# A change to a kernel

A Trainium2 kernel in raw Bass. Each change is traced through the code before it is run; then its result is given, and at the end why.

## The inputs

The reference program's inputs, by name, type and shape:

~~~text
x: float32 [64, 64, 128]
ctx_1024: float32 [64, 64, 128]
mask_BxS2_ik1: int32 [64, 64]
L0_attn_W_qkv: float32 [384, 128]
L0_attn_W_proj: float32 [128, 128]
L0_xattn_Wq: float32 [128, 128]
L0_xattn_bq: float32 [128]
L0_xattn_Wk: float32 [128, 128]
L0_xattn_bk: float32 [128]
L0_xattn_Wv: float32 [128, 128]
L0_xattn_bv: float32 [128]
L0_xattn_Wo: float32 [128, 128]
L0_xattn_bo: float32 [128]
L0_xattn_temperature: float32 [16, 1, 1]
L0_ffn_router_w: float32 [8, 128]
L0_ffn_router_b: float32 [8]
L0_ffn_gate_w: float32 [8, 512, 128]
L0_ffn_up_w: float32 [8, 512, 128]
L0_ffn_down_w: float32 [8, 128, 512]
L1_attn_Wq: float32 [128, 1024]
L1_attn_Wk: float32 [128, 1024]
L1_attn_Wv: float32 [128, 1024]
L1_attn_Wo: float32 [1024, 128]
L1_attn_bo: float32 [128]
L1_ffn_clip_x: float32 [1]
L1_ffn_clip_down: float32 [1]
L1_ffn_w_gate: float32 [352, 128]
L1_ffn_w_up: float32 [352, 128]
L1_ffn_w_down: float32 [128, 352]
~~~

## The kernel

This version passes the check below. Parts that the changes do not touch are left out, as marked.

~~~python
from contextlib import ExitStack
import numpy as np
import concourse.bass as bass
from concourse import mybir
P = 128
B, T, C = 64, 64, 128
NU = B * T // P
H = 16
D0 = C // H
EPS = 1e-5
NEG = -1e30
F32 = mybir.dt.float32
# ... lines 13 to 17 left out
AX = mybir.AxisListType
# ... lines 19 to 34 left out
    for blk in range(n_blocks - 3, n_blocks):
# ... lines 36 to 43 left out
    for blk in range(n_blocks - 3, n_blocks):
# ... lines 45 to 65 left out
    for blk in range(n_blocks):
# ... lines 67 to 70 left out
    for blk in range(2):
# ... lines 72 to 75 left out
    for blk in range(n_blocks - 2, n_blocks):
        step(blk, blk % 2, prev=True, nxt=n_blocks - 1 - blk)
    epilogue()
def narrow_attention_phase(nc, k):
    UB = 4
    NB = NU // UB
    ALL = 2 * NB
    BB = 2 * UB
    TOK = UB * P
# ... lines 85 to 90 left out
    with ExitStack() as ctx:
        def sb(name, shape, dt=F32):
            return ctx.enter_context(nc.sbuf_tensor(f"n_{name}", shape, dt))
        def ps(name, shape):
            return ctx.enter_context(nc.psum_tensor(f"n_{name}_ps", shape, F32))
        def sem(name):
            return nc.alloc_semaphore(f"n_{name}")
# ... lines 98 to 134 left out
        G_ps = ps("G", [P, 512])
# ... lines 136 to 233 left out
        def _(sp):
# ... lines 235 to 271 left out
            for q in kept:
                sp.wait_ge(q, NB // 2 * 16)
# ... lines 274 to 325 left out
        def _(pe):
# ... lines 327 to 331 left out
            def project_k(nb, p, rel):
# ... lines 333 to 337 left out
                nc.tensor.matmul(G_ps[:], wk[cross][:], src, start=True, stop=True).then_inc(k_ps, 1)
            def project_q(nb):
                pe.wait_ge(kT_ready, nb + 1)
                nc.tensor.matmul(G_ps[:], wq[is_cross(nb)][:], xnT[:], start=True, stop=True).then_inc(q_ps, 1)
# ... lines 342 to 492 left out
        def _(act):
            def evacuate_xT(nb):
# ... lines 495 to 497 left out
                nc.scalar.activation(xnT[:], G_ps[:], ACT.Copy).then_inc(xnT_ready, 1)
            def evacuate_k(nb):
# ... lines 500 to 502 left out
                if is_cross(nb):
                    nc.scalar.activation(KT[:], G_ps[:], ACT.Identity, bias=bk[:, 0:1]).then_inc(kT_ready, 1)
                else:
                    nc.scalar.activation(KT[:], G_ps[:], ACT.Copy).then_inc(kT_ready, 1)
            def evacuate_q(nb, p):
# ... lines 508 to 515 left out
                else:
                    nc.scalar.activation(QT[:, p, :], G_ps[:], ACT.Copy).then_inc(qT_ready, 1)
            def evacuate_v(nb, p):
# ... lines 519 to 521 left out
                for r in range(2):
                    half = slice(64 * r, 64 * r + 64)
# ... lines 524 to 526 left out
            def evacuate_oT(blk):
# ... lines 528 to 530 left out
                nc.scalar.activation(OT[:], G_ps[:], ACT.Copy).then_inc(oT_ready, 1)
            def normalise2(nb):
# ... lines 533 to 537 left out
                for u in range(UB):
                    last = nc.scalar.activation(xn2[:, i % 2, u, :], k.X[:, i * UB + u, :], ACT.Identity,
                                                bias=centre2[:, u:u + 1], scale=rstd2[:, u:u + 1])
                last.then_inc(xn2_ready, 1)
            def evacuate_x2T(nb, bank):
# ... lines 543 to 546 left out
                nc.scalar.activation(x2T[:], bank, ACT.Copy).then_inc(x2T_ready, 1)
            def keep_logits(nb, bank):
                i = nb - NB
                act.wait_ge(l_ps, i + 1)
                nc.scalar.activation(k.LG[:, i * UB:(i + 1) * UB, :], bank[:, 0:UB * NE].rearrange("p (u e) -> p u e", e=NE),
                                     ACT.Copy).then_inc(l_ready, 1)
            def exponentials(blk, u):
                act.wait_ge(d_ready, blk * UB + u + 1)
                nc.scalar.activation(E[:, u % 2, :], E[:, u % 2, :], ACT.Exp,
                                     scale=1.0 if is_cross(blk) else float(D0) ** -0.5).then_inc(e_ready, 1)
            def evacuate_e(blk, u):
# ... lines 558 to 561 left out
                nc.scalar.activation(ET[:, u % 2, :], ET_ps[:], ACT.Copy).then_inc(et_ready, 1)
            def prologue():
# ... lines 564 to 570 left out
                for dst, staged, _ in narrowed[0:2]:
                    nc.scalar.activation(dst[:], staged[:], ACT.Copy).then_inc(causal_ready, 1)
# ... lines 573 to 582 left out
            def step(blk, p, prev, nxt):
                cross = is_cross(blk)
                routed = cross and blk >= NB + 2
                for u in range(UB):
                    if isinstance(blk, int) and blk == NB - 2 and u == 1:
                        act.wait_ge(bias_ps, 1)
                        nc.scalar.activation(bias_row[:], PV_ps[:, 0:C], ACT.Copy).then_inc(bias_ready, 1)
# ... lines 590 to 622 left out
        def _(dve):
            def statistics(nb):
# ... lines 625 to 636 left out
                nc.vector.tensor_scalar(var_eps[:], mv[:, :, 1], EPS, None, ALU.add).then_inc(var_ready, 1)
# ... lines 638 to 645 left out
            def subtract_max(blk, u):
# ... lines 647 to 649 left out
                nc.vector.tensor_reduce(row_max[:, u % 2, :], src, AX.X, ALU.max).then_inc(max_done, 1)
# ... lines 651 to 656 left out
            def normalise_o(blk, u, p):
# ... lines 658 to 664 left out
                nc.vector.tensor_tensor(O[:, p, u, :].rearrange("p (j r e) -> p j r e", j=PAIRS, r=2),
                                        pv[:, :, 0:2 * D0].rearrange("p j (r e) -> p j r e", r=2),
                                        rsum[:].rearrange("p (j r) -> p j r", r=2).unsqueeze(3)
                                        .broadcast_to([P, PAIRS, 2, D0]), ALU.mult).then_inc(o_ready, 1)
# ... lines 669 to 675 left out
            def statistics2(nb):
# ... lines 677 to 686 left out
                nc.vector.tensor_scalar(var2_eps[:], mv2[:, :, 1], EPS, None, ALU.add).then_inc(var2_ready, 1)
            def centres2(nb):
# ... lines 689 to 692 left out
                nc.vector.scalar_tensor_tensor(out=centre2[:], in0=mv2[:, :, 0], scalar=-1.0, in1=rstd2[:],
                                               op0=ALU.mult, op1=ALU.mult).then_inc(centre2_ready, 1)
            def add_residual(blk):
# ... lines 696 to 699 left out
                nc.vector.tensor_tensor(x, G_ps[:].rearrange("p (u c) -> p u c", u=UB), x, ALU.add).then_inc(x_done, 1)
            def query_tables():
# ... lines 702 to 704 left out
                nc.vector.tensor_scalar(qscale[:], temp[:], float(D0) ** -0.5, None, ALU.mult).then_inc(q_tables, 1)
                dve.wait_ge(q_tables, 2)
                nc.vector.tensor_scalar(qbias[:], bq[:], qscale[:, 0:1], None, ALU.mult).then_inc(q_tables, 1)
# ... lines 708 to 748 left out
    def sb(name, shape, dt=F32):
        return ctx.enter_context(nc.sbuf_tensor(f"a1_{name}", shape, dt))
# ... lines 751 to 772 left out
    def sb(name, shape, dt=F32):
        return ctx.enter_context(nc.sbuf_tensor(f"m0_{name}", shape, dt))
# ... lines 775 to 797 left out
def plan_phase(nc, k):
# ... lines 799 to 805 left out
    with ExitStack() as ctx:
        def sb(name, shape, dt=F32):
            return ctx.enter_context(nc.sbuf_tensor(f"p_{name}", shape, dt))
        def ps(name):
            return ctx.enter_context(nc.psum_tensor(f"p_{name}_ps", [P, 512], F32))
        def sem(name):
            return nc.alloc_semaphore(f"p_{name}")
# ... lines 813 to 887 left out
        def _(dve):
# ... lines 889 to 909 left out
            tt(chosen[:, 0:N].rearrange("p (u e) -> p u e", e=NE), hot[:, 0], hot[:, 1], ALU.add).then_inc(chosen_ready, 1)
# ... lines 911 to 924 left out
            ts(base_rows[:], base[:], float(P), None, ALU.mult).then_inc(chain, 1)
# ... lines 926 to 929 left out
            nc.vector.tensor_reduce(expert_col[:], past[:], AX.X, ALU.add).then_inc(column_ready, 1)
# ... lines 931 to 940 left out
            def hot_ones(i, u, q, wait_for):
                if wait_for is not None:
                    dve.wait_ge(placed, wait_for)
                ts(row_hot[:, q], row_no[:], row_f[:, i, bass.ds(u, 1)], None, ALU.is_equal)
                ts(tile_hot[:, q], tile_no[:], tile_f[:, i, bass.ds(u, 1)], token_no[:, 0, bass.ds(u, 1)],
                   ALU.is_equal, ALU.mult).then_inc(hot_ready, 1)
# ... lines 947 to 956 left out
def expert_phase(nc, k):
# ... lines 958 to 963 left out
    with ExitStack() as ctx:
        def sb(name, shape, dt=F32):
            return ctx.enter_context(nc.sbuf_tensor(f"e_{name}", shape, dt))
        def ps(name):
            return ctx.enter_context(nc.psum_tensor(f"e_{name}_ps", [P, 512], F32))
        def sem(name):
            return nc.alloc_semaphore(f"e_{name}")
# ... lines 971 to 979 left out
        G_ps = [ps(f"G{i}") for i in range(2)]
        U_ps = [ps(f"U{i}") for i in range(2)]
# ... lines 982 to 988 left out
        silu_ready = sem("silu_ready")
# ... lines 990 to 992 left out
        y_ready = sem("y_ready")
        stored = [sem("stored0"), sem("stored1")]
# ... lines 995 to 1007 left out
        def _(sp):
            def body(t, j, left):
                p = j % 2
                wait_here(sp, y_ready, t + 1, passed)
                sp.dma_start(k.slot_out[bass.ds(t * P, P), :], y[:, p, :]).then_inc(stored[p], 16)
                if isinstance(t, int) and t == Q - 1:
                    for dst, name in k.wide_constants:
                        sp.dma_start(dst[:], k.d[name]).then_inc(k.wide_in, 16)
            tiles(sp, body)
            for p, q in enumerate(stored):
                sp.wait_ge(q, (NT + 1 - p) // 2 * 16)
        @block.scalar
        def _(act):
            def fetch(t, p):
# ... lines 1022 to 1025 left out
                nc.scalar.activation(up_here[:, p, :], up_w[:, bass.ds(e * F, F)], ACT.Copy).then_inc(w_here, 1)
# ... lines 1027 to 1029 left out
            def body(t, j, left):
# ... lines 1031 to 1034 left out
                nc.scalar.activation(silu[:, p, :], G_ps[p][:], ACT.Silu).then_inc(silu_ready, 1)
# ... lines 1036 to 1038 left out
            for nb in range(2):
                nc.scalar.activation(k.where[:, nb], k.slots[:, :, nb * 2:nb * 2 + 2], ACT.Copy).then_inc(k.where_ready, 1)
        @block.tensor
        def _(pe):
# ... lines 1043 to 1060 left out
            def down(t, j, e):
                p = j % 2
                pe.wait_ge(hT_ready, t + 1)
                if later(t, 2):
                    pe.wait_ge(y_ready, t - 1)
                for c in range(FC):
                    mm = nc.tensor.matmul(Y_ps[p][:, 0:C], hT[:, p, c * P:(c + 1) * P], down_w[:, bass.ds(e * F + c * C, C)],
                                          start=(c == 0), stop=(c == FC - 1))
                mm.then_inc(y_done, 1)
# ... lines 1070 to 1084 left out
        def _(dve):
# ... lines 1086 to 1090 left out
            def output(t, p):
                dve.wait_ge(y_done, t + 1)
                if later(t, 2):
                    dve.wait_ge(stored[p], (t // 2) * 16)
                nc.vector.tensor_copy(y[:, p, :], Y_ps[p][:, 0:C]).then_inc(y_ready, 1)
# ... lines 1096 to 1099 left out
            def body(t, j, left):
# ... lines 1101 to 1105 left out
                dve.wait_ge(silu_ready, t + 1)
# ... lines 1107 to 1109 left out
                nc.vector.tensor_tensor(hT[:, p, :], U_ps[p][:], silu[:, p, :], ALU.mult).then_inc(hT_ready, 1)
# ... lines 1111 to 1122 left out
def wide_attention_phase(nc, k):
    UB = 2
    NB = NU // UB
    BB = 2 * UB
    TOK = UB * P
    D1 = 64
    G = H // 4
# ... lines 1130 to 1134 left out
    with ExitStack() as ctx:
        def sb(name, shape, dt=F32):
            return ctx.enter_context(nc.sbuf_tensor(f"{n}_{name}", shape, dt))
        def ps(name, shape):
            return ctx.enter_context(nc.psum_tensor(f"{n}_{name}_ps", shape, F32))
        def sem(name):
            return nc.alloc_semaphore(f"{n}_{name}")
# ... lines 1142 to 1168 left out
        S_ps = ps("S", [P, GH, 512])
        setup = sem("setup")
# ... lines 1171 to 1210 left out
        def _(pool):
# ... lines 1212 to 1249 left out
            def prologue():
                nc.gpsimd.memset(minus_half[:], -0.5).then_inc(setup, 1)
# ... lines 1252 to 1254 left out
                pool.wait_ge(setup, 1)
# ... lines 1256 to 1282 left out
        def _(pe):
# ... lines 1284 to 1320 left out
            def scores(blk, g):
# ... lines 1322 to 1328 left out
                for h in range(GH):
                    half = slice(64 * (h % 2), 64 * (h % 2) + 64)
# ... lines 1331 to 1411 left out
        def _(act):
            def normalise(nb):
# ... lines 1414 to 1416 left out
                for u in range(UB):
                    last = nc.scalar.activation(xn[:, u, :], k.X[:, nb * UB + u, :], ACT.Identity,
                                                bias=centre[:, u:u + 1], scale=rstd[:, u:u + 1])
                last.then_inc(xn_ready, 1)
            def keep_xT(nb):
# ... lines 1422 to 1424 left out
                nc.scalar.activation(xnT_v[:], xnT[:], ACT.Copy).then_inc(xnT_v_ready, 1)
# ... lines 1426 to 1433 left out
            def evacuate_v(blk, g):
# ... lines 1435 to 1438 left out
                nc.scalar.activation(V[:, g % 2].rearrange("p b e -> p (b e)"), V_ps, ACT.Copy).then_inc(v_ready, 1)
            def exponentials(blk, g):
                act.wait_ge(d_ready, blk * G + g + 1)
                nc.scalar.activation(E[:, g % 2, :], E[:, g % 2, :], ACT.Exp, scale=SCALE).then_inc(e_ready, 1)
            def evacuate_e(blk, g):
# ... lines 1444 to 1447 left out
                nc.scalar.activation(ET[:, g % 2, :], KE_ps[:], ACT.Copy).then_inc(et_ready, 1)
            def evacuate_o(blk, g):
# ... lines 1450 to 1453 left out
                nc.scalar.activation(OT[:, g % 2].rearrange("p u j t -> p u (j t)"), VQ_ps[:, :, 0:2 * P], ACT.Copy)\
                    .then_inc(ot_ready, 1)
            def slots_of(nb, p):
# ... lines 1457 to 1459 left out
                nc.scalar.activation(where[:, p], k.slots[:, :, bass.ds(nb * UB, UB)], ACT.Copy).then_inc(where_ready, 1)
# ... lines 1461 to 1487 left out
        def _(dve):
            def combine(nb, i, p):
# ... lines 1490 to 1492 left out
                for u in range(UB):
                    x = k.X[:, nb * UB + u, :]
                    last = nc.vector.scalar_tensor_tensor(out=x, in0=expert_rows[:, p, i, u, :],
                                                          scalar=k.gates[:, i, bass.ds(nb * UB + u, 1)], in1=x,
                                                          op0=ALU.mult, op1=ALU.add)
                last.then_inc(combined, 1)
            def statistics(nb):
                wait_here(dve, combined, nb * 2 + 2, passed)
                for u in range(UB):
                    last = nc.vector.bn_stats(stats[:, u, :], k.X[:, nb * UB + u, :])
# ... lines 1503 to 1508 left out
                nc.vector.tensor_scalar(var_eps[:], mv[:, :, 1], EPS, None, ALU.add).then_inc(var_ready, 1)
            def centres(nb):
# ... lines 1511 to 1513 left out
                nc.vector.scalar_tensor_tensor(out=centre[:], in0=mv[:, :, 0], scalar=-1.0, in1=rstd[:],
                                               op0=ALU.mult, op1=ALU.mult).then_inc(centre_ready, 1)
            def products(bank, dst):
                src = bank.rearrange("p (r t) -> p r t", t=T)
                for i, table in enumerate((cos, sin)):
                    last = nc.vector.tensor_tensor(dst[:, i].rearrange("p a (b t) -> p (a b) t", t=T), src,
                                                   table[:].unsqueeze(1).broadcast_to([P, 2 * BB, T]), ALU.mult)
# ... lines 1521 to 1533 left out
            def subtract_max(blk, g):
# ... lines 1535 to 1538 left out
                nc.vector.tensor_reduce(top, src, AX.X, ALU.max).then_inc(max_ready, 1)
# ... lines 1540 to 1542 left out
                nc.vector.tensor_tensor(E[:, g % 2, :].rearrange("p (h u t) -> p h u t", u=UB, t=T), src,
                                        top.unsqueeze(3).broadcast_to([P, GH, UB, T]), ALU.subtract).then_inc(d_ready, 1)
            def reciprocals(blk, g):
                n_ = blk * G + g
                dve.wait_ge(e_ready, n_ + 1)
                nc.vector.tensor_reduce(row_sum[:, g % 2, :], E[:, g % 2, :].rearrange("p (j t) -> p j t", t=T), AX.X, ALU.add)\
# ... lines 1549 to 1553 left out
            def add_residual(blk):
                dve.wait_ge(x_biased, blk + 1)
                dve.wait_ge(y_ps, (blk + 1) * G)
                x = k.X[:, bass.ds(blk * UB, UB), :]
                nc.vector.tensor_tensor(x, Y_ps[:, 0:TOK].rearrange("p (u c) -> p u c", u=UB), x, ALU.add)\
# ... lines 1559 to 1597 left out
MAGIC = 1.5 * 2.0 ** 23
QMAX = 127.0
def tail_phase(nc, k):
    UB = 4
    NB = NU // UB
    BB = 2 * UB
    TOK = UB * P
    I = k.d["L1_ffn_w_down"].shape[1]
    NC = (I + P - 1) // P
    ROWS = [min(P, I - c * P) for c in range(NC)]
    LAST = ROWS[-1]
# ... lines 1609 to 1611 left out
    with ExitStack() as ctx:
        def sb(name, shape, dt=F32):
            return ctx.enter_context(nc.sbuf_tensor(f"{n}_{name}", shape, dt))
        def ps(name, shape, dt=F32):
            return ctx.enter_context(nc.psum_tensor(f"{n}_{name}_ps", shape, dt))
        def sem(name):
            return nc.alloc_semaphore(f"{n}_{name}")
        ctxT = sb("ctxT", [P, AHEAD, TOK])
# ... lines 1620 to 1629 left out
        xnT = sb("xnT", [P, 2, TOK])
# ... lines 1631 to 1635 left out
        ET = sb("ET", [T, TOK])
# ... lines 1637 to 1641 left out
        wT = sb("wT", [P, 2, NC * P], BF16)
# ... lines 1643 to 1650 left out
        h_max = sb("h_max", [P, NB * NC])
        all_max = sb("all_max", [P, 4])
        scale = sb("scale", [P, 2])
        inv = sb("inv", [P, 2])
        gu_scale = sb("gu_scale", [P, 2 * NC])
        out_scale = sb("out_scale", [P, 1])
        out_row = sb("out_row", [P, C])
        tx = sb("tx", [P, 2, TOK])
        xq = sb("xq", [P, 2, TOK], BF16)
# ... lines 1660 to 1666 stand in the diff
        xT_ps = ps("xT", [P, 512])
        S_ps = [ps(f"S{i}", [P, 512]) for i in range(2)]
        ET_ps = ps("ET", [P, 512])
        PV_ps = [ps(f"PV{i}", [P, 512]) for i in range(2)]
        T_ps = [ps(f"T{i}", [P, 1024], BF16) for i in range(2)]
        G_ps = S_ps
        U_ps = [ET_ps, PV_ps[0]]
        D_ps = [xT_ps, PV_ps[1]]
# ... lines 1675 to 1677 left out
        setup = sem("setup")
# ... lines 1679 to 1718 left out
        g_ps = sem("g_ps")
        u_ps = sem("u_ps")
        silu_ready = sem("silu_ready")
        h_done = sem("h_done")
# ... lines 1723 to 1728 stand in the diff
        d_ps = sem("d_ps")
        y_scaled = sem("y_scaled")
        y_ready = sem("y_ready")
        stored = [sem("stored0"), sem("stored1")]
        N_WEIGHTS = 2 * NC + 2
        out_d = k.out.rearrange("(u r) t d -> (r t) u d", r=2)
        block = ctx.enter_context(nc.Block())
        def units(blk):
            return slice(blk * UB, (blk + 1) * UB)
        @block.sync
        def _(sp):
            def load_ctx(nb):
                p = nb % AHEAD
                if nb >= AHEAD:
                    sp.wait_ge(pv_ps, nb - AHEAD + 1)
                sp.dma_start(ctxT[:, p, :], d["ctxT"][:, nb * TOK:(nb + 1) * TOK]).then_inc(ctx_in[p], 16)
                sp.dma_start(ctxK[:, p, :, :], d["ctxK"][:, nb * BB:(nb + 1) * BB, :]).then_inc(ctx_in[p], 16)
            sp.dma_start(mask[:], d["mask"]).then_inc(mask_in, 16)
            load_ctx(0)
            for w, name in zip(w_rows, ("L1_ffn_w_gate", "L1_ffn_w_up")):
                for c in range(NC):
                    sp.dma_start(w[0:ROWS[c], c, :], d[name][c * P:c * P + ROWS[c], :]).then_inc(w_in, 16)
            sp.dma_start(w_down[:], d["L1_ffn_w_down"]).then_inc(w_in, 16)
# ... lines 1752 to 1763 stand in the diff
                pool.wait_ge(var_ready[s], nb + 1)
                if nb >= 1:
                    pool.wait_ge(xn_ready if s == 0 else XN_ready, nb)
                nc.gpsimd.tensor_tensor(rstd[s][:], var_eps[s][:], minus_half[:], ALU.pow).then_inc(rstd_ready[s], 1)
            def normalise_e(nb):
                pool.wait_ge(rsum_ready, nb + 1)
                e = E[:, nb % 2]
                nc.gpsimd.tensor_tensor(e, e, rsum[:, nb % 2, :].unsqueeze(2).broadcast_to([P, UB, T]), ALU.mult)\
                    .then_inc(en_ready, 1)
            def normalise(nb):
                pool.wait_ge(centre_ready[1], nb + 1)
                for u in range(UB):
                    last = nc.gpsimd.tensor_scalar(XN[:, nb * UB + u, :], k.X[:, nb * UB + u, :], rstd[1][:, u:u + 1],
                                                   centre[1][:, u:u + 1], ALU.mult, ALU.add)
                last.then_inc(XN_ready, 1)
            def quantise_x(blk):
                if blk >= 2:
                    pool.wait_ge(xq_ready, blk - 1)
                t = tx[:, blk % 2, :]
                nc.gpsimd.tensor_scalar(t, XN[:, units(blk), :].rearrange("p u c -> p (u c)"), inv[:, 0:1], MAGIC,
                                        ALU.mult, ALU.add).then_inc(tx_ready, 1)
                if blk >= 2:
# ... lines 1786 to 1797 stand in the diff
            power(0, 0)
            pool.wait_ge(rstd_ready[0], 1)
            for g, w in enumerate(w_rows):
                nc.gpsimd.memset(w[LAST:P, NC - 1, :], 1.0).then_inc(setup, 1)
# ... lines 1802 to 1809 stand in the diff
            for blk in range(NB):
                if blk >= 2:
                    normalise(blk - 2)
                if blk + 3 < NB:
# ... lines 1814 to 1816 left out
                if blk >= 1:
                    power(1, blk - 1)
            power(1, NB - 1)
            pool.wait_ge(scale_steps, 2)
# ... lines 1821 to 1827 stand in the diff
            def transpose_x(nb):
                pe.wait_ge(xn_ready, nb + 1)
                if nb >= 1:
                    pe.wait_ge(xnT_ready, nb)
# ... lines 1832 to 1834 left out
            def scores(nb):
# ... lines 1836 to 1845 left out
                for b in range(BB):
                    half = slice(64 * (b % 2), 64 * (b % 2) + 64)
                    mm = nc.tensor.matmul(bank[half, (b // 2) * T:(b // 2 + 1) * T], xnT[:, p, b * T:(b + 1) * T],
# ... lines 1849 to 1857 left out
            def weigh_values(blk):
# ... lines 1859 to 1861 left out
                for b in range(BB):
                    half = slice(64 * (b % 2), 64 * (b % 2) + 64)
                    mm = nc.tensor.matmul(PV_ps[blk % 2][half, (b // 2) * C:(b // 2 + 1) * C], ET[:, b * T:(b + 1) * T],
# ... lines 1865 to 1873 left out
            def transpose_weights():
# ... lines 1875 to 1878 left out
                for c in range(NC):
                    mm = nc.tensor.transpose(T_ps[1][0:ROWS[c], c * P:(c + 1) * P], wd_q[:, c * P:c * P + ROWS[c]], k.identb[:])
# ... lines 1881 to 1888 left out
            def gate_up(blk, chunks):
                pe.wait_ge(xqT_ready, blk + 1)
                for c in chunks:
                    n_ = blk * NC + c
# ... lines 1893 to 1907 stand in the diff
                                              wdT[0:ROWS[c], c, :], start=(c == 0), stop=(c == NC - 1))
                mm.then_inc(d_ps, 1)
            transpose_x(0)
            pe.wait_ge(pad_ready, 1)
            scores(0)
            transpose_x(1)
# ... lines 1914 to 1928 left out
                    turn_xq(blk + 1)
                gate_up(blk, range(1, NC))
            whole_max(1)
            pe.wait_ge(scale_steps, 5)
# ... lines 1933 to 1940 stand in the diff
                act.wait_ge(centre_ready[s], nb + 1)
                if s == 0 and nb >= 2:
                    act.wait_ge(xnT_ps, nb - 1)
                for u in range(UB // 2 if s and nb == NB - 1 else UB):
                    dst = XN[:, nb * UB + u, :] if s else xn[:, nb % 2, u, :]
                    last = nc.scalar.activation(dst, k.X[:, nb * UB + u, :], ACT.Identity, bias=centre[s][:, u:u + 1],
                                                scale=rstd[s][:, u:u + 1])
                last.then_inc(XN_ready if s else xn_ready, 1)
            def evacuate_xT(nb):
# ... lines 1950 to 1952 left out
                nc.scalar.activation(xnT[:, nb % 2, :], xT_ps[:], ACT.Copy).then_inc(xnT_ready, 1)
            def exponentials(nb):
# ... lines 1955 to 1959 left out
                for u in range(UB):
                    last = nc.scalar.activation(E[:, p, u, :], S_ps[p][:, u * T:(u + 1) * T], ACT.Exp, bias=low[:, p, u:u + 1],
                                                scale=float(C) ** -0.5, accum_out=row_sum[:, p, u:u + 1])
                last.then_inc(e_ready, 1)
            def evacuate_e(blk):
# ... lines 1965 to 1967 left out
                nc.scalar.activation(ET[:], ET_ps[0:T, :], ACT.Copy).then_inc(et_ready, 1)
            def evacuate_weights():
                act.wait_ge(wt_ps, 1)
                nc.scalar.activation(wT[:].rearrange("p g n -> p (g n)"), T_ps[0][:, 0:2 * NC * P], ACT.Copy).then_inc(wt_ready, 1)
                act.wait_ge(wt_ps, 2)
                for c in range(NC):
                    last = nc.scalar.activation(wdT[0:ROWS[c], c, :], T_ps[1][0:ROWS[c], c * P:(c + 1) * P], ACT.Copy)
                last.then_inc(wt_ready, 1)
            def take_magic_x(blk):
# ... lines 1977 to 1982 left out
                nc.scalar.activation(xq[:, blk % 2, :], tx[:, blk % 2, :], ACT.Copy, bias=-MAGIC).then_inc(xq_ready, 1)
            def evacuate_xq(blk):
# ... lines 1985 to 1987 left out
                nc.scalar.activation(xqT[:, blk % 2, :], T_ps[blk % 2][:, 0:TOK], ACT.Copy).then_inc(xqT_ready, 1)
            def silu(blk, c):
                n_ = blk * NC + c
                r = n_ % 2
# ... lines 1992 to 2009 stand in the diff
            evacuate_xT(1)
            exponentials(0)
            normalise(0, 2)
            for blk in range(NB):
# ... lines 2014 to 2020 left out
                if blk == 0:
                    act.wait_ge(w_in, 16 * N_WEIGHTS)
                    nc.scalar.activation(sig[:], clip[:], ACT.Exp, scale=-1.0).then_inc(sig_exp, 1)
# ... lines 2024 to 2027 left out
            nc.scalar.activation(warm[:], k.ones_row[0:1, 0:1], ACT.Silu)
# ... lines 2029 to 2032 left out
            for blk in range(NB):
                silu(blk, 0)
                silu(blk, 1)
                if blk + 1 < NB:
                    evacuate_xq(blk + 1)
                silu(blk, 2)
# ... lines 2039 to 2052 stand in the diff
                if s:
                    dve.wait_ge(x_done, nb + 1)
                for u in range(UB):
                    last = nc.vector.bn_stats(stats[s][:, u, :], k.X[:, nb * UB + u, :])
                last.then_inc(stats_done[s], 1)
# ... lines 2058 to 2062 left out
                nc.vector.tensor_scalar(var_eps[s][:], mv[s][:, :, 1], EPS, None, ALU.add).then_inc(var_ready[s], 1)
            def centres(s, nb):
# ... lines 2065 to 2067 left out
                nc.vector.scalar_tensor_tensor(out=centre[s][:], in0=mv[s][:, :, 0], scalar=-1.0, in1=rstd[s][:],
                                               op0=ALU.mult, op1=ALU.mult).then_inc(centre_ready[s], 1)
            def maxima(nb):
# ... lines 2071 to 2073 left out
                nc.vector.tensor_reduce(row_max[:, p, :], src, AX.X, ALU.max).then_inc(max_done, 1)
# ... lines 2075 to 2077 left out
                nc.vector.tensor_scalar(low[:, p, :], row_max[:, p, :], -(float(C) ** -0.5), None, ALU.mult).then_inc(low_ready, 1)
# ... lines 2079 to 2084 left out
            def add_residual(blk):
                dve.wait_ge(pv_ps, blk + 1)
                x = k.X[:, units(blk), :]
                nc.vector.tensor_tensor(x, PV_ps[blk % 2][:].rearrange("p (u c) -> p u c", u=UB), x, ALU.add).then_inc(x_done, 1)
            def normalise_half():
                dve.wait_ge(centre_ready[1], NB)
                for u in range(UB // 2, UB):
                    last = nc.vector.tensor_scalar(XN[:, (NB - 1) * UB + u, :], k.X[:, (NB - 1) * UB + u, :], rstd[1][:, u:u + 1],
                                                   centre[1][:, u:u + 1], ALU.mult, ALU.add)
                last.then_inc(XN_half, 1)
            def magnitude_x(nb):
                dve.wait_ge(XN_ready, nb + 1)
                nc.vector.tensor_reduce(x_max[:, nb:nb + 1], XN[:, units(nb), :].rearrange("p u c -> p (u c)"),
                                        AX.X, ALU.max, apply_absolute_value=True).then_inc(xmax_done, 1)
            def weight_scales():
                dve.wait_ge(setup, 4)
                dve.wait_ge(w_in, 16 * N_WEIGHTS)
                for g in range(2):
                    nc.vector.tensor_reduce(w_max[:, g * NC:(g + 1) * NC], w_rows[g][:], AX.X, ALU.max, apply_absolute_value=True)
                nc.vector.tensor_reduce(w_max[:, 2 * NC:2 * NC + 1], w_down[:], AX.X, ALU.max, apply_absolute_value=True)\
                    .then_inc(w_steps, 1)
                dve.wait_ge(w_steps, 1)
                nc.vector.tensor_scalar(w_scale[:], w_max[:], 1.0 / QMAX, None, ALU.mult).then_inc(w_steps, 1)
                dve.wait_ge(w_steps, 2)
                nc.vector.reciprocal(w_inv[:], w_scale[:]).then_inc(w_inv_ready, 1)
            def sigmoids():
                dve.wait_ge(sig_exp, 1)
                nc.vector.tensor_scalar(sig[:], sig[:], 1.0, None, ALU.add).then_inc(sig_steps, 1)
                dve.wait_ge(sig_steps, 1)
                nc.vector.reciprocal(sig[:], sig[:]).then_inc(sig_steps, 1)
            def find_scale(i, maxima):
                nc.vector.tensor_reduce(all_max[:, 2 * i:2 * i + 1], maxima[:], AX.X, ALU.max).then_inc(local_max, 1)
                dve.wait_ge(max_row, i + 1)
                nc.vector.tensor_reduce(all_max[0:1, 2 * i + 1:2 * i + 2], xT_ps[0:1, 2 * P:3 * P], AX.X, ALU.max)\
                    .then_inc(top_ready, 1)
                dve.wait_ge(max_spread, i + 1)
                nc.vector.tensor_scalar(scale[:, i:i + 1], xT_ps[:, 3 * P:3 * P + 1], sig[:, i:i + 1], 1.0 / QMAX,
                                        ALU.mult, ALU.mult).then_inc(scale_steps, 1)
                dve.wait_ge(scale_steps, 2 * i + 1)
                nc.vector.reciprocal(inv[:, i:i + 1], scale[:, i:i + 1]).then_inc(scale_steps, 1)
                dve.wait_ge(scale_steps, 2 * i + 2)
            def quantise_first_x():
                nc.vector.tensor_scalar(tx[:, 0, :], XN[:, units(0), :].rearrange("p u c -> p (u c)"), inv[:, 0:1], MAGIC,
                                        ALU.mult, ALU.add).then_inc(first_tx_ready, 1)
            def clip_x(blk):
                if blk:
                    dve.wait_ge(tx_ready, blk)
                else:
                    dve.wait_ge(first_tx_ready, 1)
                t = tx[:, blk % 2, :]
# ... lines 2135 to 2173 stand in the diff
                    dve.wait_ge(wq_steps, 3 * g)
                nc.vector.tensor_tensor(w_t[:].rearrange("p (c n) -> p c n", n=C), w_rows[g][:],
                                        w_inv[:, g * NC:(g + 1) * NC].unsqueeze(2).broadcast_to([P, NC, C]), ALU.mult)\
                    .then_inc(wq_steps, 1)
                dve.wait_ge(wq_steps, 3 * g + 1)
                nc.vector.tensor_scalar(w_t[:], w_t[:], MAGIC, MAGIC - QMAX - 1.0, ALU.add, ALU.max).then_inc(wq_steps, 1)
                dve.wait_ge(wq_steps, 3 * g + 2)
                nc.vector.tensor_scalar(w_q[:, g].rearrange("p c n -> p (c n)"), w_t[:], MAGIC + QMAX, MAGIC,
                                        ALU.min, ALU.subtract).then_inc(wq_steps, 1)
            def quantise_down():
                dve.wait_ge(wq_steps, 6)
                t = w_t[:, 0:I]
                nc.vector.tensor_scalar(t, w_down[:], w_inv[:, 2 * NC:2 * NC + 1], MAGIC, ALU.mult, ALU.add).then_inc(wq_steps, 1)
                dve.wait_ge(wq_steps, 7)
                nc.vector.tensor_scalar(t, t, MAGIC - QMAX - 1.0, MAGIC + QMAX, ALU.max, ALU.min).then_inc(wq_steps, 1)
                dve.wait_ge(wq_steps, 8)
                nc.vector.tensor_scalar(wd_q[:], t, MAGIC, None, ALU.subtract).then_inc(wq_steps, 1)
# ... lines 2191 to 2195 left out
            nc.vector.tensor_scalar(pad[:], mask[:], 0.0, NEG, ALU.is_equal, ALU.mult).then_inc(pad_ready, 1)
# ... lines 2197 to 2240 left out
            nc.vector.tensor_scalar(gu_scale[:], w_scale[:, 0:2 * NC], scale[:, 0:1], None, ALU.mult).then_inc(gu_ready, 1)
            dve.wait_ge(gu_ready, 1)
            for blk in range(NB):
                hidden(blk)
            dve.wait_ge(hmax_done, NB * NC)
# ... lines 2246 to 2260 stand in the diff
    k.out = out
    with ExitStack() as ctx:
        def sb(name, shape, dt=F32):
            return ctx.enter_context(nc.sbuf_tensor(name, shape, dt))
        k.X = sb("X", [P, NU, C])
# ... lines 2266 to 2308 left out
def laid_out(inputs):
# ... lines 2310 to 2314 left out
    f["L1_ffn_clips"] = np.broadcast_to(np.stack([a["L1_ffn_clip_x"], a["L1_ffn_clip_down"]], 1), (P, 2))
# ... lines 2316 to 2351 left out
~~~

## The check

Each version is built for the chip and then run in the instruction-level simulator with its race detector on. The run must end, and the outputs must be finite and agree with the reference within bounds. A version can fail by a data race, a semaphore race, a deadlock, NaN or inf, wrong values, a read of memory that it has not written, or a refusal by the build. The simulator fills memory that was never written with NaN and refuses most reads of bytes that still belong to an earlier tile.

## Change 1, to the kernel above

~~~diff
--- before.py
+++ after.py
@@ -1660,7 +1660,6 @@
         xqT = sb("xqT", [P, 2, TOK], BF16)
         act_g = sb("act_g", [P, 2, TOK])
         HT = sb("HT", [P, NC, NB * TOK])
-        th = sb("th", [P, 2, NC * TOK])
         hq = sb("hq", [P, 2, NC * TOK], BF16)
         y = sb("y", [P, 2, TOK])
         warm = sb("warm", [1, 1])
@@ -1723,6 +1722,7 @@
         hmax_done = sem("hmax_done")
         row_ps = sem("row_ps")
         row_ready = sem("row_ready")
+        first_th_ready = sem("first_th_ready")
         th_ready = [sem(f"th_ready{i}") for i in range(2)]
         clipped = sem("clipped")
         hq_ready = sem("hq_ready")
@@ -1752,12 +1752,17 @@
             sp.dma_start(clip[:], d["L1_ffn_clips"]).then_inc(w_in, 16)
             for nb in range(1, NB):
                 load_ctx(nb)
-            for blk in range(NB):
+            for blk in range(NB - 1):
                 sp.wait_ge(y_ready, blk + 1)
                 sp.dma_start(out_d[:, units(blk), :], y[:, blk % 2, :].rearrange("p (u c) -> p u c", c=C))\
                     .then_inc(stored[blk % 2], 16)
-            for q in stored:
-                sp.wait_ge(q, 16 * NB // 2)
+            for half in range(2):
+                sp.wait_ge(y_ready, NB + half)
+                us = slice((NB - 1) * UB + 2 * half, (NB - 1) * UB + 2 * half + 2)
+                sp.dma_start(out_d[:, us, :], y[:, (NB - 1) % 2, 2 * half * C:2 * (half + 1) * C]
+                             .rearrange("p (u c) -> p u c", c=C)).then_inc(stored[(NB - 1) % 2], 16)
+            sp.wait_ge(stored[0], 16 * NB // 2)
+            sp.wait_ge(stored[1], 16 * (NB // 2 + 1))
         @block.gpsimd
         def _(pool):
             def power(s, nb):
@@ -1786,12 +1791,9 @@
                     pool.wait_ge(tx_ready, blk)
                     nc.gpsimd.tensor_scalar(t, t, MAGIC - QMAX - 1.0, MAGIC + QMAX, ALU.max, ALU.min).then_inc(tx_clipped[2], 1)
             def quantise_h(blk):
-                if blk >= 2:
-                    pool.wait_ge(hq_ready, blk - 1)
                 for c in range(1, NC):
-                    last = nc.gpsimd.tensor_scalar(th[0:ROWS[c], blk % 2, c * TOK:(c + 1) * TOK],
-                                                   HT[0:ROWS[c], c, blk * TOK:(blk + 1) * TOK], inv[0:ROWS[c], 1:2], MAGIC,
-                                                   ALU.mult, ALU.add)
+                    h = HT[:, c, blk * TOK:(blk + 1) * TOK]
+                    last = nc.gpsimd.tensor_scalar(h, h, inv[:, 1:2], MAGIC, ALU.mult, ALU.add)
                 last.then_inc(th_ready[1], 1)
             nc.gpsimd.memset(minus_half[:], -0.5).then_inc(setup, 1)
             pool.wait_ge(setup, 1)
@@ -1802,8 +1804,6 @@
                 pool.wait_ge(setup, g + 2)
             nc.gpsimd.memset(h_max[:], 0.0).then_inc(setup, 1)
             pool.wait_ge(setup, 4)
-            nc.gpsimd.memset(th[LAST:P, :, (NC - 1) * TOK:NC * TOK], 0.0).then_inc(setup, 1)
-            pool.wait_ge(setup, 5)
             power(0, 1)
             power(0, 2)
             normalise_e(0)
@@ -1821,7 +1821,7 @@
             for blk in range(1, NB):
                 quantise_x(blk)
             pool.wait_ge(scale_steps, 4)
-            for blk in range(NB):
+            for blk in range(1, NB):
                 quantise_h(blk)
         @block.tensor
         def _(pe):
@@ -1893,15 +1893,15 @@
                     r = n_ % 2
                     if n_ >= 2:
                         pe.wait_ge(h_done, n_ - 1)
-                    nc.tensor.matmul(G_ps[r][0:ROWS[c], :], wT[:, 0, c * P:c * P + ROWS[c]], xqT[:, blk % 2, :],
+                    nc.tensor.matmul(G_ps[r][:], wT[:, 0, c * P:(c + 1) * P], xqT[:, blk % 2, :],
                                      start=True, stop=True).then_inc(g_ps, 1)
-                    nc.tensor.matmul(U_ps[r][0:ROWS[c], :], wT[:, 1, c * P:c * P + ROWS[c]], xqT[:, blk % 2, :],
+                    nc.tensor.matmul(U_ps[r][:], wT[:, 1, c * P:(c + 1) * P], xqT[:, blk % 2, :],
                                      start=True, stop=True).then_inc(u_ps, 1)
-            def down(blk):
-                pe.wait_ge(hq_ready, blk + 1)
+            def down(blk, half=None):
+                pe.wait_ge(hq_ready, blk + 1 + (half or 0))
                 if blk >= 2:
                     pe.wait_ge(y_ready, blk - 1)
-                for u in range(UB):
+                for u in range(UB) if half is None else range(2 * half, 2 * half + 2):
                     for c in range(NC):
                         mm = nc.tensor.matmul(D_ps[blk % 2][:, u * C:(u + 1) * C],
                                               hq[0:ROWS[c], blk % 2, c * TOK + u * P:c * TOK + (u + 1) * P],
@@ -1933,8 +1933,10 @@
             nc.tensor.matmul(D_ps[0][:, 0:C], out_scale[:, 0:1].broadcast_to([P, P]), k.ident[:], start=True, stop=True)\
                 .then_inc(row_ps, 1)
             pe.wait_ge(row_ready, 1)
-            for blk in range(NB):
+            for blk in range(NB - 1):
                 down(blk)
+            for half in range(2):
+                down(NB - 1, half)
         @block.scalar
         def _(act):
             def normalise(s, nb):
@@ -1992,18 +1994,17 @@
                 act.wait_ge(g_ps, n_ + 1)
                 if n_ >= 2:
                     act.wait_ge(h_done, n_ - 1)
-                nc.scalar.activation(act_g[0:ROWS[c], r, :], G_ps[r][0:ROWS[c], :], ACT.Silu,
-                                     scale=gu_scale[0:ROWS[c], c:c + 1]).then_inc(silu_ready, 1)
+                nc.scalar.activation(act_g[:, r, :], G_ps[r][:], ACT.Silu, scale=gu_scale[:, c:c + 1]).then_inc(silu_ready, 1)
             def quantise_h(blk):
-                if blk >= 2:
-                    act.wait_ge(hq_ready, blk - 1)
-                nc.scalar.activation(th[:, blk % 2, 0:TOK], HT[:, 0, blk * TOK:(blk + 1) * TOK], ACT.Copy, bias=MAGIC,
-                                     scale=inv[:, 1:2]).then_inc(th_ready[0], 1)
-            def take_magic_h(blk):
+                h = HT[:, 0, blk * TOK:(blk + 1) * TOK]
+                nc.scalar.activation(h, h, ACT.Copy, bias=MAGIC, scale=inv[:, 1:2]).then_inc(th_ready[0], 1)
+            def take_magic_h(blk, a=0, b=TOK):
                 act.wait_ge(clipped, blk + 1)
                 if blk >= 2:
                     act.wait_ge(d_ps, blk - 1)
-                nc.scalar.activation(hq[:, blk % 2, :], th[:, blk % 2, :], ACT.Copy, bias=-MAGIC).then_inc(hq_ready, 1)
+                q = hq[:, blk % 2, :].rearrange("p (c t) -> p c t", t=TOK)
+                nc.scalar.activation(q[:, :, a:b], HT[:, :, blk * TOK + a:blk * TOK + b], ACT.Copy, bias=-MAGIC)\
+                    .then_inc(hq_ready, 1)
             normalise(0, 0)
             evacuate_xT(0)
             normalise(0, 1)
@@ -2039,14 +2040,15 @@
                 if blk + 2 < NB:
                     take_magic_x(blk + 2)
             act.wait_ge(scale_steps, 4)
-            quantise_h(0)
-            quantise_h(1)
+            for blk in range(3):
+                quantise_h(blk)
             take_magic_h(0)
-            for blk in range(NB):
+            for blk in range(1, NB - 1):
                 if blk + 2 < NB:
                     quantise_h(blk + 2)
-                if blk + 1 < NB:
-                    take_magic_h(blk + 1)
+                take_magic_h(blk)
+            take_magic_h(NB - 1, 0, TOK // 2)
+            take_magic_h(NB - 1, TOK // 2, TOK)
         @block.vector
         def _(dve):
             def statistics(s, nb):
@@ -2135,39 +2137,47 @@
                 nc.vector.tensor_scalar(t, t, MAGIC - QMAX - 1.0, MAGIC + QMAX, ALU.max, ALU.min).then_inc(tx_clipped[blk], 1)
             def hidden(blk):
                 def chunk(c):
-                    return HT[0:ROWS[c], c, blk * TOK:(blk + 1) * TOK]
+                    return HT[:, c, blk * TOK:(blk + 1) * TOK]
                 def magnitude(c):
                     n_ = blk * NC + c
                     dve.wait_ge(h_done, n_ + 1)
-                    nc.vector.tensor_reduce(h_max[0:ROWS[c], n_:n_ + 1], chunk(c), AX.X, ALU.max,
+                    nc.vector.tensor_reduce(h_max[0:ROWS[c], n_:n_ + 1], chunk(c)[0:ROWS[c], :], AX.X, ALU.max,
                                             apply_absolute_value=True).then_inc(hmax_done, 1)
                 for c in range(NC):
                     n_ = blk * NC + c
                     r = n_ % 2
                     dve.wait_ge(u_ps, n_ + 1)
                     dve.wait_ge(silu_ready, n_ + 1)
-                    nc.vector.scalar_tensor_tensor(out=chunk(c), in0=U_ps[r][0:ROWS[c], :],
-                                                   scalar=gu_scale[0:ROWS[c], NC + c:NC + c + 1],
-                                                   in1=act_g[0:ROWS[c], r, :], op0=ALU.mult, op1=ALU.mult).then_inc(h_done, 1)
+                    nc.vector.scalar_tensor_tensor(out=chunk(c), in0=U_ps[r][:], scalar=gu_scale[:, NC + c:NC + c + 1],
+                                                   in1=act_g[:, r, :], op0=ALU.mult, op1=ALU.mult).then_inc(h_done, 1)
                     if c > 0:
                         magnitude(c - 1)
                 magnitude(NC - 1)
+            def quantise_first_h():
+                h = HT[:, 1:NC, 0:TOK]
+                nc.vector.tensor_scalar(h, h, inv[:, 1:2], MAGIC, ALU.mult, ALU.add).then_inc(first_th_ready, 1)
             def clip_h(blk):
-                for c in range(2):
-                    dve.wait_ge(th_ready[c], blk + 1)
-                t = th[:, blk % 2, :]
+                dve.wait_ge(th_ready[0], blk + 1)
+                if blk:
+                    dve.wait_ge(th_ready[1], blk)
+                else:
+                    dve.wait_ge(first_th_ready, 1)
+                t = HT[:, :, blk * TOK:(blk + 1) * TOK]
                 nc.vector.tensor_scalar(t, t, MAGIC - QMAX - 1.0, MAGIC + QMAX, ALU.max, ALU.min).then_inc(clipped, 1)
-            def output(blk):
+            def output(blk, half=None):
                 p = blk % 2
-                dve.wait_ge(d_ps, blk + 1)
-                nc.vector.tensor_tensor(D_ps[p][:].rearrange("p (u c) -> p u c", c=C), D_ps[p][:].rearrange("p (u c) -> p u c", c=C),
-                                        out_row[:].unsqueeze(1).broadcast_to([P, UB, C]), ALU.mult).then_inc(y_scaled, 1)
+                h = half or 0
+                us = range(UB) if half is None else range(2 * half, 2 * half + 2)
+                cols = slice(us[0] * C, (us[-1] + 1) * C)
+                prod = D_ps[p][:, cols].rearrange("p (u c) -> p u c", c=C)
+                dve.wait_ge(d_ps, blk + 1 + h)
+                nc.vector.tensor_tensor(prod, prod, out_row[:].unsqueeze(1).broadcast_to([P, len(us), C]), ALU.mult)\
+                    .then_inc(y_scaled, 1)
                 if blk >= 2:
                     dve.wait_ge(stored[p], (blk // 2) * 16)
-                dve.wait_ge(y_scaled, blk + 1)
-                nc.vector.tensor_tensor(y[:, p, :].rearrange("p (u c) -> p u c", c=C),
-                                        D_ps[p][:].rearrange("p (u c) -> p u c", c=C), k.X[:, units(blk), :], ALU.add)\
-                    .then_inc(y_ready, 1)
+                dve.wait_ge(y_scaled, blk + 1 + h)
+                nc.vector.tensor_tensor(y[:, p, cols].rearrange("p (u c) -> p u c", c=C), prod,
+                                        k.X[:, blk * UB + us[0]:blk * UB + us[-1] + 1, :], ALU.add).then_inc(y_ready, 1)
             def quantise_rows(g):
                 dve.wait_ge(w_inv_ready, 1)
                 if g:
@@ -2246,15 +2256,18 @@
             find_scale(1, h_max)
             nc.vector.tensor_scalar(out_scale[:], w_scale[:, 2 * NC:2 * NC + 1], scale[:, 1:2], None, ALU.mult)\
                 .then_inc(scale_steps, 1)
+            quantise_first_h()
+            clip_h(0)
             dve.wait_ge(row_ps, 1)
             nc.vector.tensor_copy(out_row[:], D_ps[0][:, 0:C]).then_inc(row_ready, 1)
-            dve.wait_ge(setup, 5)
-            clip_h(0)
+            clip_h(1)
             dve.wait_ge(row_ready, 1)
-            for blk in range(NB):
-                if blk + 1 < NB:
-                    clip_h(blk + 1)
+            for blk in range(NB - 1):
+                if blk + 2 < NB:
+                    clip_h(blk + 2)
                 output(blk)
+            for half in range(2):
+                output(NB - 1, half)
 def decoder_kernel(nc, dram, out):
     k = Core()
     k.d = dram
~~~

### Trace

1. Hunks in order, all in `tail_phase` (UB = 4, NB = 8, TOK = 512, C = 128; NC = 3, since `silu(blk, 0..2)` runs per block).
- `th` is removed; semaphore `first_th_ready` is added.
- SP: seven whole stores, then two half stores of block 7; the final `stored` counts change.
- Pool `quantise_h` works in place on `HT`, on all partitions, and loses its `hq_ready` wait; the `th` memset and fifth `setup` increment go; the loop starts at block 1.
- PE `gate_up` writes all partitions of `G_ps`, `U_ps`; `down` gains `half`; block 7 is split.
- ACT `silu` covers all partitions; `quantise_h` is in place; `take_magic_h` reads `HT` columns `a:b`; the loop is reordered.
- DVE `hidden` writes all partitions; `quantise_first_h` is new; `clip_h` is in place; `output` gains `half`; the closing sequence is reordered.

2. Are the rows LAST..127 of chunk 2 written before the wider reads? Pool runs `memset(w[LAST:P, NC - 1, :], 1.0)`, `w_max` reduces all of `w_rows[g][:]`, so the scale there is 1/127 and `w_inv` is finite. `quantise_rows` writes whole `w_q[:, g]`, and `evacuate_weights` copies `T_ps[0][:, 0:2 * NC * P]` into all of `wT`. The lines that transpose into `T_ps[0]` are left out; the printed copy reads every column of that range. `gu_scale[:]` is written whole. `G_ps`, `U_ps`, `act_g` and `HT` now get all 128 partitions from their own writers. The padded values are finite products. They stay out of the result: `magnitude` takes `chunk(c)[0:ROWS[c], :]` and `down` takes `hq[0:ROWS[c], ...]`.

3. Do the in-place writes to `HT` follow the reads of `magnitude`? DVE waits `hmax_done >= 24`, then `find_scale(1, h_max)` raises `scale_steps` to 4. Pool has `pool.wait_ge(scale_steps, 4)`, ACT has `act.wait_ge(scale_steps, 4)`, and DVE itself ends `find_scale` with `dve.wait_ge(scale_steps, 4)`, which also covers `inv[:, 1:2]` for `quantise_first_h`. All three writers are behind the last read. Their regions are disjoint: ACT takes chunk 0, Pool chunks 1 and 2 of blocks 1 to 7, DVE chunks 1 and 2 of block 0.

4. `clip_h` counts. Pool's block b brings `th_ready[1]` to b, ending at 7; `clip_h(b)` waits for b. ACT's block b brings `th_ready[0]` to b + 1; the order is 0, 1, 2, then `blk + 2` for blk = 1..5, giving 3..7, eight in all. `clip_h(0)` waits `first_th_ready >= 1`, which guards the read after DVE's own write. DVE issues clips 0, 1, then 2..7 for blk = 0..5. `take_magic_h(b)` waits `clipped >= b + 1`. The dropped `hq_ready` waits guarded reuse of the two `th` slots; each block of `HT` has its own columns, so nothing is reused. `setup` now ends at 4 and both waits for 5 are gone.

5. `hq_ready` and `hq`. Blocks 0..6 give 1..7, the halves give 8 and 9. `down(7, 0)` waits 8 and reads units 0, 1, columns `c*512 + 0..255`, written by `take_magic_h(7, 0, 256)`. `down(7, 1)` waits 9 and reads columns 256..511. Both halves wait `d_ps >= 6`, the end of `down(5)`, the previous reader of slot 1. The SBUF side is ordered.

6. Deadlock? `take_magic_h(b)` needs `clipped` b + 1 and `down(b - 2)`. `clip_h(b + 2)` comes before `output(b)` and needs `quantise_h(b + 2)`, issued by ACT after `take_magic_h(b - 1)`, which needs `down(b - 3)`, which needs `output(b - 5)`, earlier on DVE. `row_ps` depends on `scale_steps >= 5`, raised by the `out_scale` instruction ahead of `quantise_first_h`. No cycle forms.

7. `y` and the stores. `y_ready` gives 1..7 for blocks 0..6, then 8 and 9; SP waits `NB + half` = 8, 9. `stored[0]` collects blocks 0, 2, 4, 6 = 64, matching `16 * NB // 2`. `stored[1]` collects 1, 3, 5 and two halves = 80, matching `16 * (NB // 2 + 1)`. `output(7, 0)` waits `stored[1] >= 48`; only three stores can have been issued, because the first half store needs `y_ready >= 8`. `output(7, 1)` repeats that wait, already passed on the same queue. The final wait of 80 needs both half stores in full. Indices: half 1 stores `y[:, 1, 256:512]` to units 30, 31, and adds `k.X[:, 30:32, :]`. These agree.

8. The PSUM bank of block 7. `D_ps = [xT_ps, PV_ps[1]]`, so block 7 uses `PV_ps[1]`, shape `[P, 512]` fp32: 2048 bytes a partition, one bank's size. `down(7, 0)` writes columns 0..255 on 128 partitions and raises `d_ps` to 8. `down(7, 1)` waits `hq_ready >= 9` and `y_ready >= 6`, then writes columns 256..511 of the same tensor. `output(7, 0)` waits `dve.wait_ge(d_ps, blk + 1 + h)` = 8, then reads and rewrites columns 0..255 with `tensor_tensor(prod, prod, ...)` and reads them again for `y`.

9. Is `output(7, 0)` ordered against the matmuls of `down(7, 1)`? For DVE to come first, PE would need `y_ready >= 8`; it waits only for 6, met by `output(5)`. `hq_ready >= 9` comes from ACT, whose second half waits `clipped >= 8` (clip 7, issued before `output(5)`) and `d_ps >= 6`; neither carries anything about `output(7, 0)`. For PE to come first, DVE would need `d_ps >= 9`; it waits for 8. No printed wait orders the pair either way. The Trainium skill, page "PSUM — Partial Sum Buffer", states that two engines on one bank and quadrant collide even at disjoint columns, and that guarding goes by bank, not address. Both accesses span all four quadrants. Before the change `output(blk)` waited for the whole of `down(blk)`, and PE returned to that bank only after `y_ready`. The split therefore leaves a TensorE write and a VectorE read and write of one bank unordered.

10. The written-bits. Each unit opens with `start=(c == 0)` and finishes its three matmuls before the next unit starts, so no group loses its bits; the clear touches bits, not the data of half 0. For block 0, `pe.wait_ge(row_ready, 1)` still keeps `down(0)` behind the copy of `out_row`.

11. Legality. Pool touches only SBUF; the DVE instructions take one PSUM tensor, as `prod, prod` names output and first input; the output pattern `q[:, :, a:b]` steps within the partition. Space shrinks by `th`.

12. Weighing. Counts, indices and padded rows close in steps 2 to 7. The one open fault is step 9: the missing order holds on every schedule, and the split invites the overlap in time. The bytes are disjoint, so a pass is possible if the two happen not to be flagged. The forecast is a PSUM bank conflict on `PV_ps[1]` between `down(7, 1)` and `output(7, 0)`.

Verdict before the run: it fails with a data race (chance of passing: 30 in 100).

### Result

The version failed with a data race.

~~~text
PsumBankConflict: PSUM bank conflict (core 0): DVE READ(t1_PV1_ps) and the earlier PE WRITE(t1_PV1_ps) both use PSUM bank 5, partitions 0-31, and nothing orders them: the earlier instruction is PE instruction #8495 and engine DVE is only synchronized with PE instructions through #8489.
Prior Instruction I-11983 :  PE Matmult out=[dt.float32@t1_PV1_ps_set+384:[[512, 128], [1, 128]]] in=[dt.bfloat16@t1_wdT_set+256:[[384, 96], [1, 128]], dt.bfloat16@t1_hq_set+2944:[[3072, 96], [1, 128]]] start_tensor_calc=False stop_tensor_calc=True tile_size=(128, 128) tile_position=(0, 0)  update:S[t1_d_ps]++1
Current Instruction I-12866 : DVE TensorTensor wait:S[t1_d_ps]>=8 out=[dt.float32@t1_PV1_ps_set:[[512, 128], [1, 256]]] in=[dt.float32@t1_PV1_ps_set:[[512, 128], [1, 256]], dt.float32@t1_out_row_set:[[128, 128], [0, 2], [1, 128]]] op=AluOpType.mult  update:S[t1_y_scaled]++1
~~~

## Trying a fix

Step 9 found this: the PE write is the last matmul of `down(7, 1)` (unit 3, +384, #8495), while `d_ps>=8` carries the DVE read of `output(7, 0)` only through #8489. The second half needs the other bank, `D_ps[0]`, behind `output(6)`; that keeps the split's independence.

~~~diff
--- before.py
+++ after.py
@@ -1901,8 +1901,8 @@
                 pe.wait_ge(hq_ready, blk + 1 + (half or 0))
                 if blk >= 2:
-                    pe.wait_ge(y_ready, blk - 1)
+                    pe.wait_ge(y_ready, blk - 1 + (half or 0))
                 for u in range(UB) if half is None else range(2 * half, 2 * half + 2):
                     for c in range(NC):
-                        mm = nc.tensor.matmul(D_ps[blk % 2][:, u * C:(u + 1) * C],
+                        mm = nc.tensor.matmul(D_ps[(blk + (half or 0)) % 2][:, u * C:(u + 1) * C],
                                               hq[0:ROWS[c], blk % 2, c * TOK + u * P:c * TOK + (u + 1) * P],
                                               wdT[0:ROWS[c], c, :], start=(c == 0), stop=(c == NC - 1))
@@ -2170,5 +2170,5 @@
                 us = range(UB) if half is None else range(2 * half, 2 * half + 2)
                 cols = slice(us[0] * C, (us[-1] + 1) * C)
-                prod = D_ps[p][:, cols].rearrange("p (u c) -> p u c", c=C)
+                prod = D_ps[(p + h) % 2][:, cols].rearrange("p (u c) -> p u c", c=C)
                 dve.wait_ge(d_ps, blk + 1 + h)
                 nc.vector.tensor_tensor(prod, prod, out_row[:].unsqueeze(1).broadcast_to([P, len(us), C]), ALU.mult)\
~~~

`down(7, 1)` now writes `D_ps[0]` after `y_ready >= 7`, the end of `output(6)`, its last reader; `output(7, 0)` keeps `D_ps[1]`, and `output(7, 1)` reads `D_ps[0]` after `d_ps >= 9`. `output(6)` needs nothing from block 7's matmuls, so no cycle forms. Increment counts and space stay as they were. The remaining risk is a fault at the closing half stores or in the values, which the first stop hid; steps 5 and 7 speak against it. Chance of passing: 92 in 100.

The patched version passed the check.

The run confirms that the second half in `D_ps[0]`, behind `y_ready >= 7`, meets no further conflict and that values and counts hold; the patched version was not run on a chip. The patch cures the fault and keeps the split. It gives up the freedom of `down(7, 1)` to overlap `output(6)`. Waiting for `y_ready >= 8` in the old bank would also order the pair, at the cost of the overlap with `output(7, 0)`.

## Why change 1 failed

Accesses by two engines to one PSUM bank in a shared quadrant of 32 partitions need an order, even at disjoint columns. The message applies that rule, and the Trainium skill, page "PSUM — Partial Sum Buffer", agrees: such accesses raise an error and corrupt reads when they overlap in time, so a chip would be harmed whenever these two do (not run). In the earlier kernel `output(blk)` waited for the whole of `down(blk)`.

The trace in hindsight. Step 9 decided it, on the bank and waits set out in step 8. Step 2 rested on the left-out transposes into `T_ps[0]`; the patched version keeps the widened reads unchanged and passes, which settles the padded rows in the simulator. Step 12's doubt that disjoint bytes might go unflagged is settled: the message reports the missing order by bank and partitions.

To carry over. When a PSUM-producing step is split into halves so that evacuation overlaps the remaining matmuls, check whether both halves lie in one bank. Disjoint columns in a shared quadrant still need either a wait between the engines or separate banks.
